# A change to a kernel

A Trainium2 kernel in raw Bass. Each change is traced through the code before it is run; then its result is given, and at the end why.

## The inputs

The reference program's inputs, by name, type and shape:

~~~text
x: float32 [16, 64, 512]
ctx_4096: float32 [16, 64, 512]
pos_BxS2: int32 [16, 64]
mask_BxSxS2_ik0: int32 [16, 64, 64]
L0_xattn_Wq: float32 [512, 4096]
L0_xattn_bq: float32 [4096]
L0_xattn_Wkv: float32 [512, 2048]
L0_xattn_bkv: float32 [2048]
L0_xattn_Wo: float32 [4096, 512]
L0_xattn_bo: float32 [512]
L0_ffn_W_base: float32 [512, 512]
L0_ffn_b_base: float32 [512]
L0_ffn_W_gate: float32 [8, 512]
L0_ffn_W_thr: float32 [1, 512]
L0_ffn_b_thr: float32 [1]
L0_ffn_A: float32 [8, 16, 512]
L0_ffn_B: float32 [8, 512, 16]
L1_xattn_Wq: float32 [512, 4096]
L1_xattn_Wk: float32 [512, 1024]
L1_xattn_Wv: float32 [512, 1024]
L1_xattn_Wo: float32 [4096, 512]
L1_ffn_W_res: float32 [16, 512]
L1_ffn_W_pre: float32 [4, 512]
L1_ffn_W_post: float32 [4, 512]
L1_ffn_H_res_base: float32 [4, 4]
L1_ffn_H_pre_base: float32 [4]
L1_ffn_H_post_base: float32 [4]
L1_ffn_gate: float32 [1]
L1_ffn_W_branch: float32 [128, 128]
~~~

## The kernel

This version passes the check below. Parts that the changes do not touch are left out, as marked.

~~~python
from contextlib import ExitStack
import numpy as np
import concourse.bass as bass
from concourse import mybir
ALU = mybir.AluOpType
ACT = mybir.ActivationFunctionType
AX = mybir.AxisListType
F32 = mybir.dt.float32
F32R = mybir.dt.float32r
I32 = mybir.dt.int32
U8 = mybir.dt.uint8
P = 128
B, S = 16, 64
D = 512
NT = B * S
TILES = NT // P
HALF = NT // 2
HT = TILES // 2
HB = B // 2
KC = D // P
GROUPS, GH, DH = 8, 4, 128
PAIRS = HB // 2
EXPERTS, RANK = 8, 16
STREAMS, CH = 4, 128
MAX_POS = 512
SCALE = 1.0 / float(np.sqrt(np.float32(DH)))
MASKED = float(np.float32(-1e9) * np.sqrt(np.float32(DH)))
LN_EPS = 1e-5
RMS_EPS = 1.1920929e-07
TAU = 0.1
DVE_TILES, ACT_TILES = 4, 3
SEGMENTS, ROUNDS, ROUND = 3, 4, 4
START_LEVELS, SEGMENT_LEVELS = 5, 3 + 6 * ROUNDS * ROUND
RING = 6
FFN0_SET = GROUPS
L1_SET = GROUPS + 1
def bass_two_layers(nc, x_in_ap, ctx_t, pos, mask, wq0, bqkv0, wkv0, wo0, bo0, wbase_t, bbase, gates_t,
                    b_thr, a_t, b_mat, wq1, wk1, wv1, wo1, mix_t, mix_base, gate, w_branch, tables, out):
    with ExitStack() as ctx:
        def sb(name, shape, dt=F32):
            return ctx.enter_context(nc.sbuf_tensor(name, shape, dt))
        def sem(name):
            return ctx.enter_context(nc.semaphore(name))
# ... lines 44 to 60 left out
        o_hi = sb("o_hi", [P, GH, HALF], F32R)
# ... lines 62 to 65 left out
        cos = sb("cos", [P, NT])
        sin = sb("sin", [P, NT])
# ... lines 68 to 84 left out
        ring = ctx.enter_context(nc.psum_tensor("ring", [P, RING, 512], F32))
        scores = ctx.enter_context(nc.psum_tensor("scores", [P, 2, 512], F32))
# ... lines 87 to 99 left out
        pos_order, onehot_ready, tables_ready = sem("pos_order"), sem("onehot_ready"), sem("tables_ready")
        tables_hi_done, tables_lo_done = sem("tables_hi_done"), sem("tables_lo_done")
        tables_out, mask_done = sem("tables_out"), sem("mask_done")
# ... lines 103 to 108 left out
        gate_exp_in, gate_exp_out, gate_wide, gate_wide_t, hw_ready, ffn_sum, ffn_added = [
            sem(n) for n in ("gate_exp_in", "gate_exp_out", "gate_wide", "gate_wide_t", "hw_ready", "ffn_sum", "ffn_added")]
# ... lines 111 to 120 left out
        att = [{n: sem(f"{n}{layer}") for n in (
            "scores_ready",
            "masked",
            "row_max",
            "shifted",
            "exp_done",
# ... lines 127 to 145 left out
        )} for layer in range(2)]
        def layer_of(a):
            return 1 if a is att[1] else 0
        def bank(s, j):
            return ring[:, (15 * (s % 2) + j) % RING, :]
        def tok(t):
            return slice(t * P, (t + 1) * P)
        def half(h):
            return slice(h * HALF, (h + 1) * HALF)
        def qk_done(a):
            return a["qk_out"] if layer_of(a) else a["qk_read"]
# ... lines 157 to 160 left out
        def by_seq(ap):
            return ap.rearrange("p (b s) -> p b s", s=S)
        def o_view(o, b):
            return o[:, :, tok(b)].rearrange("p h (b q) -> p b h q", b=2)
        tables_raw = probs[:].rearrange("p a b k -> p (a b k)")
        tables_hi, tables_lo = (w[:].rearrange("p h n -> p (h n)")[:, 0:KC * 2 * P] for w in (wo_hi, wo_lo))
        def one_hots(c):
            return (o_hi, o_lo)[c // 2][:, 2 * (c % 2):2 * (c % 2) + 2, :].rearrange("p a n -> p (a n)")
        table_bank = [ring[:, b, :] for b in (3, 4, 5, 1)]
        z_nat_of = [q, rot, q, rot, q, wo_raw, wq_raw, wo_raw]
        Z, T, K = (rot[:, 2, i * P:(i + 1) * P].rearrange("p (t i j) -> p t i j", i=STREAMS, j=STREAMS) for i in range(3))
        lse = rot[:, 3, 0:2 * TILES * STREAMS].rearrange("p (a t n) -> p a t n", a=2, n=STREAMS)
        fac = rot[:, 3, 64:64 + 2 * TILES * STREAMS].rearrange("p (a t n) -> p a t n", a=2, n=STREAMS)
        red = rot[:, 3, 128:128 + 2 * TILES * STREAMS].rearrange("p (a t n) -> p a t n", a=2, n=STREAMS)
        pool_terms = [rot[:, 0:2, :], probs[:].rearrange("p a b k -> p a (b k)")]
        def mix_term(i, j):
            return (cos, sin)[j // 2][:, half(j % 2)] if i % 2 else q[:, j, :]
        mix_bank = [ring[:, b, :] for b in (5, 0)]
        sum_bank = [ring[:, b, :] for b in (4, 5, 2)]
        def levels_done(c):
            return c * (2 * SEGMENT_LEVELS) + 2 * START_LEVELS
        def halves(ap, h):
            return ap[:, h * HT:(h + 1) * HT]
        def over_rows(ap):
            return ap.unsqueeze(2).broadcast_to([P, HT, STREAMS, STREAMS])
        def over_cols(ap):
            return ap.unsqueeze(3).broadcast_to([P, HT, STREAMS, STREAMS])
        def turned(ap):
            return ap.rearrange("p t i j -> p t j i")
# ... lines 190 to 199 left out
            def qkv_loads(layer):
                return ((wq_raw, wq_of[layer], D, wq_in, wq_lo_done),
                        (wk_raw, wk_of[layer], DH, wk_in, wk_lo_done),
                        (wv_raw, wv_of[layer], DH, wv_in, wv_lo_done))
            def load_w(raw, src, width, arrived, split, g, split_sets):
                if split_sets is not None:
                    sp.wait_ge(split, split_sets)
                sp.dma_start(raw[:], src[:, :, bass.ds(g * width, width)]).then_inc(arrived, 16)
            def load_qkv(layer, g, split_sets):
                for load in qkv_loads(layer):
                    load_w(*load, g, split_sets)
            def load_qk_bias(g):
                sp.dma_start(qk_bias[:], bqkv0[:, bass.ds(g * (GH + 2), GH + 1)]).then_inc(qk_bias_in, 16)
            def load_v_bias(g):
                sp.dma_start(v_bias[:], bqkv0[:, bass.ds(g * (GH + 2) + GH, 2)]).then_inc(v_bias_in, 16)
            def load_wo(layer, g):
                sp.dma_start(wo_raw[:], wo_of[layer][:, bass.ds(g, 1), :, :].rearrange("p a h n -> p (a h) n")).then_inc(wo_in, 16)
# ... lines 217 to 272 left out
        def _(pe):
            def split_product(dst, hi_a, lo_a, hi_b, lo_b, stop=True):
                n = len(hi_a)
                for c in range(n):
                    pe.matmul(dst, hi_a[c], hi_b[c], start=(c == 0), stop=False)
                    pe.matmul(dst, hi_a[c], lo_b[c], start=False, stop=False)
                    last = pe.matmul(dst, lo_a[c], hi_b[c], start=False, stop=stop and c == n - 1)
                return last
            def chunks(w, cols=slice(0, DH)):
                return [w[:, c, cols] for c in range(w.shape[1])]
            def norm_turn(m, tiles=range(HT)):
                for t in tiles:
                    pe.wait_ge(z_nat_ready, HT * m + t + 1)
                    if HT * m + t >= 2:
                        pe.wait_ge(z_split, HT * m + t - 1)
                    dst = scores[:, t % 2, :]
                    for c in range(KC):
                        last = pe.transpose(dst[:, tok(c)], z_nat_of[m][:, t, tok(c)], ident[:])
                    last.then_inc(zt_ready, 1)
            def project_qk(a, h, dst_of, new_set=None, previous=None, prologue=False):
                if new_set is not None and not prologue:
                    pe.wait_ge(wq_hi_done, new_set + 1)
                    pe.wait_ge(wq_lo_done, new_set + 1)
                for i in range(GH):
                    if prologue and i < GH - 1:
                        pe.wait_ge(wq_hi_part, (GH - 1) * layer_of(a) + i + 1)
                        pe.wait_ge(wq_lo_part, (GH - 1) * layer_of(a) + i + 1)
                    elif prologue:
                        pe.wait_ge(wq_hi_done, new_set + 1)
                        pe.wait_ge(wq_lo_done, new_set + 1)
                    if previous is not None and i >= 1:
                        pe.wait_ge(a["o_split"], previous + i)
                    split_product(dst_of(1 + i), chunks(wq_hi, tok(i)), chunks(wq_lo, tok(i)),
                                  chunks(z_hi, half(h)), chunks(z_lo, half(h))).then_inc(a["qk_ready"], 1)
                if prologue and layer_of(a):
                    norm_turn(5, (0, 1))
                if new_set is not None:
                    pe.wait_ge(wk_hi_done, new_set + 1)
                    pe.wait_ge(wk_lo_done, new_set + 1)
                    pe.wait_ge(ctx_lo_done, 1)
                if previous is not None:
                    pe.wait_ge(a["o_split"], previous + GH)
                split_product(dst_of(1 + GH), chunks(wk_hi), chunks(wk_lo),
                              chunks(ctx_hi, half(h)), chunks(ctx_lo, half(h))).then_inc(a["qk_ready"], 1)
            def project_out(a, dst_of, tiles=range(HT)):
                for i in tiles:
                    split_product(dst_of(7 + i), chunks(o_hi, tok(i)), chunks(o_lo, tok(i)),
                                  chunks(wo_hi, slice(0, D)), chunks(wo_lo, slice(0, D))).then_inc(a["op_ready"], 1)
            def step(a, g, h, first=False, last=False):
                s = g * 2 + h
                n = g + L1_SET * layer_of(a)
                def make_scores():
                    pe.wait_ge(qk_done(a), s * 5 + 5)
                    if first:
                        pe.wait_ge(z_split, HT * (4 * layer_of(a) + 2))
                    else:
                        pe.wait_ge(a["pt_split"], s * 4)
                    for hp in range(2):
                        for b in range(HB):
                            width = 2 * S if b < HB - 1 else S
                            mm = pe.matmul(scores[:, hp, b * S:b * S + width],
                                           q_by_seq[:, b, 2 * hp:2 * hp + 2, :].rearrange("p h s -> p (h s)"),
                                           k[:, b * S:b * S + width], start=True, stop=True)
                        mm.then_inc(a["scores_ready"], 1)
                if not first:
                    make_scores()
                if h == 0:
                    pe.wait_ge(wv_hi_done, n + 1)
                    pe.wait_ge(wv_lo_done, n + 1)
                if first:
                    pe.wait_ge(a["qk_read"], 3)
                elif not (isinstance(s, int) and s == 1):
                    pe.wait_ge(a["o_added"], s * 4 - 4)
                split_product(bank(h, 0), chunks(wv_hi), chunks(wv_lo),
                              chunks(ctx_hi, half(h)), chunks(ctx_lo, half(h))).then_inc(a["vt_ready"], 1)
                if first:
                    make_scores()
                    if not layer_of(a):
                        pe.wait_ge(tables_out, 4)
                        pe.wait_ge(ctx_lo_done, 2)
                if last:
                    pe.wait_ge(a["o_split"], s * 4)
                    pe.wait_ge(wo_hi_done, g + GROUPS * layer_of(a) + 1)
                    pe.wait_ge(wo_lo_done, g + GROUPS * layer_of(a) + 1)
                    project_out(a, lambda j: bank(h, j))
                else:
                    project_qk(a, 1 - h, lambda j: bank(h, j), new_set=(n + 1 if h else None),
                               previous=(None if first else s * 4 - 4))
                for hp in range(2):
                    pe.wait_ge(a["probs_ready"], s * 2 + hp + 1)
                    for b in range(PAIRS):
                        mm = pe.transpose(scores[:, hp, tok(b)],
                                          probs[:, hp, 2 * b:2 * b + 2, :].rearrange("p b k -> p (b k)"), ident[:])
                    mm.then_inc(a["pt_ready"], 1)
                pe.wait_ge(a["vt_out"], s + 1)
                for b in range(PAIRS):
                    mm = pe.transpose(bank(h, 6)[:, tok(b)], v_t[:, tok(b)], ident[:])
                mm.then_inc(a["vtr_ready"], 1)
                if not first and not last:
                    pe.wait_ge(a["o_split"], s * 4)
                    if h:
                        n_wo = g + GROUPS * layer_of(a)
                        pe.wait_ge(wo_hi_done, n_wo + 1)
                        pe.wait_ge(wo_lo_done, n_wo + 1)
                    pe.wait_ge(a["qk_read"], s * 5 + 5 + GH)
                    project_out(a, lambda j: bank(h, j), (0, 1))
                if not last:
                    pe.wait_ge(a["qk_read"], s * 5 + 10)
                pe.wait_ge(a["v_split"], s + 1)
                for b in range(PAIRS):
                    if b % 2 == 0:
                        pe.wait_ge(a["pt_split"], s * 4 + b + 2)
                    if b >= 2 and not first:
                        pe.wait_ge(a["o_added"], s * 4 - 4 + b - 1)
                    dst = bank(h, 11 + b)
                    pe.matmul(dst, v_hi[:, b, :], probs_t_hi[:, b, :, :], start=True, stop=False)
                    pe.matmul(dst, v_hi[:, b, :], probs_t_lo[:, b % 2, :, :], start=False, stop=False)
                    pe.matmul(dst, v_lo[:, b, :], probs_t_hi[:, b, :, :], start=False, stop=True).then_inc(a["pv_ready"], 1)
                    if b == 1 and not first and not last:
                        project_out(a, lambda j: bank(h, j), (2, 3))
            def look_up_tables():
                pe.wait_ge(att[0]["qk_read"], GH)
                pe.wait_ge(tables_lo_done, 1)
                for c in range(KC):
                    pe.wait_ge(onehot_ready, c + 1)
                    for i, dst in enumerate(table_bank):
                        cols = slice((2 * c + i // 2) * P, (2 * c + i // 2 + 1) * P)
                        pe.matmul(dst, tables_hi[:, cols], one_hots(c)[:, half(i % 2)], start=(c == 0), stop=False)
                        mm = pe.matmul(dst, tables_lo[:, cols], one_hots(c)[:, half(i % 2)], start=False, stop=(c == KC - 1))
                mm.then_inc(tables_ready, 1)
            def attention(layer):
                a = att[layer]
                if not layer:
                    norm_turn(0)
                pe.wait_ge(z_split, HT * (4 * layer + 1))
                project_qk(a, 0, lambda j: bank(1, j), new_set=L1_SET * layer, prologue=True)
                if layer:
                    norm_turn(5, (2, 3))
                else:
                    norm_turn(1)
                    look_up_tables()
                pe.wait_ge(zeros_made, 2)
                step(a, 0, 0, first=True)
                step(a, 0, 1)
                with pe.Fori(1, GROUPS - 1) as g:
                    step(a, g, 0)
                    step(a, g, 1)
                step(a, GROUPS - 1, 0)
                step(a, GROUPS - 1, 1, last=True)
                m = 4 * layer + 2
                norm_turn(m, (0, 1))
                pe.wait_ge(a["o_split"], 8 * GROUPS)
                pe.wait_ge(a["o_added"], 8 * GROUPS - 4)
                project_out(a, lambda j: bank(0, j), (0, 1))
                norm_turn(m, (2, 3))
                project_out(a, lambda j: bank(0, j), (2, 3))
            pe.wait_ge(ident_made, 2)
            attention(0)
            base_bank = [ring[:, b, :] for b in (4, 5, 0, 1)]
            for h in range(2):
                def base(tiles):
                    for t in tiles:
                        if h:
                            pe.wait_ge(ffn_added, t + 1)
                        mm = split_product(base_bank[t], chunks(z_hi, tok(HT * h + t)), chunks(z_lo, tok(HT * h + t)),
                                           chunks(wq_hi, slice(0, D)), chunks(wq_lo, slice(0, D)), stop=False)
                    return mm
                pe.wait_ge(z_split, HT * (3 + h))
                if h == 0:
                    pe.wait_ge(wk_lo_done, FFN0_SET + 1)
                    pe.wait_ge(wv_lo_done, FFN0_SET + 1)
                    pe.wait_ge(att[0]["o_added"], 8 * GROUPS - 1)
                else:
                    pe.wait_ge(hw_ready, 1)
# ... lines 447 to 452 left out
                if h == 0:
                    pe.wait_ge(att[0]["o_added"], 8 * GROUPS)
                base((0, 1))
                pe.wait_ge(ffn_hg_out, 2 * h + 2)
                for t in range(HT):
                    mm = pe.transpose(ring[:, 3, tok(t)], v_t[:, tok(t)], ident[:])
                mm.then_inc(gate_cols, 1)
                norm_turn(3 + h, (0, 1))
                base((2, 3)).then_inc(base_done, 1)
                pe.wait_ge(gate_wide, h + 1)
                for t in range(HT):
                    mm = pe.transpose(ring[:, 2, tok(t)], gate_wide_sb[:, t, :], ident[:])
                mm.then_inc(gate_wide_t, 1)
                norm_turn(3 + h, (2, 3))
                pe.wait_ge(hw_ready, h + 1)
                pe.wait_ge(wo_in, 16 * (FFN0_SET + 1))
                for t in range(HT):
                    pe.matmul(base_bank[t], rot[:, 0, tok(t)], wo_raw[:, 0, :], start=False, stop=True)\
                        .then_inc(ffn_sum, 1)
            pe.wait_ge(ffn_added, TILES)
            attention(1)
            for h in range(2):
                if h:
                    norm_turn(7)
                pe.wait_ge(z_split, HT * (7 + h))
                if h == 0:
# ... lines 479 to 481 left out
                pe.wait_ge(mix_out, h + 1)
                pe.wait_ge(att[1]["o_added"], 8 * GROUPS - 3 + h)
                for t in range(HT):
                    mm = pe.transpose(ring[:, 1 + h, tok(t)], (k, v_t)[h][:, tok(t)], ident[:])
                mm.then_inc(mix_cols, 1)
            for h in range(2):
                pe.wait_ge(pre_sum, 3 * h + 3)
                for t in range(HT):
                    mm = pe.transpose(ring[:, 2 + h, tok(t)], rot[:, h, tok(t)], ident[:])
                mm.then_inc(pre_t_ready, 1)
                pe.wait_ge(pre_t_out, h + 1)
                pe.wait_ge(wk_in, 16 * (L1_SET + GROUPS + 1))
                for t in range(HT):
                    mm = pe.matmul(ring[:, h, tok(t)], cos[:, tok(HT * h + t)], wk_raw[:, 0, :], start=True, stop=True)
                mm.then_inc(y_ready, 1)
            for i in range(ACT_TILES):
                for j in range(STREAMS):
# ... lines 499 to 502 left out
        def _(act):
            def norm_root(m):
                act.wait_ge(var_ready, m + 1)
                act.activation(rstd[:], rstd[:], ACT.Sqrt).then_inc(std_ready, 1)
            def norm_hi(m):
                for t in range(HT):
                    act.wait_ge(zt_ready, HT * m + t + 1)
                    act.activation(z_hi[:, :, tok(HT * (m % 2) + t)],
                                   scores[:, t % 2, :].rearrange("p (c n) -> p c n", c=KC), ACT.Copy)\
                        .then_inc(z_hi_ready, 1)
            def split_wq_hi_parts(loads):
                act.wait_ge(wq_in, loads * 16)
                for i in range(GH):
                    act.activation(wq_hi[:, :, tok(i)], wq_raw[:, :, tok(i)], ACT.Copy)\
                        .then_inc(wq_hi_done if i == GH - 1 else wq_hi_part, 1)
            def split_hi(raw, hi, arrived, loads, done):
                act.wait_ge(arrived, loads * 16)
                act.activation(hi[:], raw[:], ACT.Copy).then_inc(done, 1)
            def copy_qk(a, g, idx, parity):
                act.wait_ge(qk_bias_in, g * 16 + 16)
                for i in range(5):
                    act.wait_ge(a["qk_ready"], idx + i + 1)
                    src = bank(parity, 1 + i)
                    if i < GH:
                        act.activation(q_by_seq[:, :, i, :], by_seq(src), ACT.Identity, bias=qk_bias[:, i:i + 1])\
                            .then_inc(a["qk_read"], 1)
                    else:
                        act.activation(k[:], src, ACT.Identity, bias=qk_bias[:, GH:GH + 1]).then_inc(a["qk_read"], 1)
            def step(a, g, h, last=False):
                s = g * 2 + h
                n = g + L1_SET * layer_of(a)
                n_wo = g + GROUPS * layer_of(a)
                for hp in range(2):
                    act.wait_ge(a["shifted"], s * 2 + hp + 1)
                    act.activation(probs[:, hp], probs[:, hp], ACT.Exp, scale=SCALE).then_inc(a["exp_done"], 1)
                act.wait_ge(a["vt_ready"], s + 1)
                if layer_of(a):
                    act.activation(v_t[:], bank(h, 0), ACT.Copy).then_inc(a["vt_out"], 1)
                else:
                    act.wait_ge(v_bias_in, g * 16 + 16)
                    act.activation(v_t[:], bank(h, 0), ACT.Identity, bias=v_bias[:, 1:2]).then_inc(a["vt_out"], 1)
                if last and not layer_of(a):
                    split_hi(wq_raw, wq_hi, wq_in, FFN0_SET + 1, wq_hi_done)
                    split_hi(wk_raw, wk_hi, wk_in, FFN0_SET + 1, wk_hi_done)
                if last:
                    split_hi(wv_raw, wv_hi, wv_in, n + 2, wv_hi_done)
                if not layer_of(a) and not last:
                    copy_qk(a, g + h, s * 5 + 5, h)
                act.wait_ge(a["pt_ready"], s * 2 + 2)
                for second in range(2):
                    rows = slice(S * second, S * second + S)
                    act.activation(probs_t_hi[rows, :, second, :].rearrange("p b (a n) -> p b a n", a=2),
                                   scores[rows, :, :].rearrange("p a (b n) -> p b a n", b=PAIRS),
                                   ACT.Copy).then_inc(a["pt_hi_ready"], 1)
                act.wait_ge(a["vtr_ready"], s + 1)
                act.activation(v_hi[:], bank(h, 6).rearrange("p (b n) -> p b n", b=PAIRS), ACT.Copy).then_inc(a["v_hi_ready"], 1)
                if not last:
                    if h == 0:
                        if not (isinstance(g, int) and g == GROUPS - 1):
                            act.wait_ge(a["qk_ready"], s * 5 + 10)
                            split_hi(wq_raw, wq_hi, wq_in, n + 2, wq_hi_done)
                            split_hi(wk_raw, wk_hi, wk_in, n + 2, wk_hi_done)
                    else:
                        split_hi(wv_raw, wv_hi, wv_in, n + 2, wv_hi_done)
                for b in range(PAIRS):
                    if last and b == 2:
                        norm_root(4 * layer_of(a) + 2)
                    act.wait_ge(a["pv_ready"], s * 4 + b + 1)
                    act.activation(o_view(o_hi, b), bank(h, 11 + b).rearrange("p (b h q) -> p b h q", b=2, h=GH), ACT.Copy)\
                        .then_inc(a["o_hi_ready"], 1)
                if h == 0:
                    split_hi(wo_raw, wo_hi, wo_in, n_wo + 1 + layer_of(a), wo_hi_done)
            def attention(layer):
                a = att[layer]
                if layer:
                    act.wait_ge(base_done, 2)
                    split_wq_hi_parts(L1_SET + 1)
                    split_hi(wk_raw, wk_hi, wk_in, L1_SET + 1, wk_hi_done)
                    split_hi(wv_raw, wv_hi, wv_in, L1_SET + 1, wv_hi_done)
                    norm_root(5)
                else:
                    norm_root(0)
                    split_wq_hi_parts(1)
                    norm_hi(0)
                    split_hi(wk_raw, wk_hi, wk_in, 1, wk_hi_done)
                    act.wait_ge(ctx_in[0], 16)
                    act.activation(ctx_hi[:, :, half(0)], rot[:], ACT.Copy).then_inc(ctx_hi_done, 1)
                    act.wait_ge(tables_in, 16)
                    act.activation(tables_hi, tables_raw, ACT.Copy).then_inc(tables_hi_done, 1)
                    split_hi(wv_raw, wv_hi, wv_in, 1, wv_hi_done)
                    act.wait_ge(ctx_in[1], 16)
                    act.activation(ctx_hi[:, :, half(1)], wo_raw[:], ACT.Copy).then_inc(ctx_hi_done, 1)
                    norm_root(1)
                    copy_qk(a, 0, 0, 1)
                norm_hi(4 * layer + 1)
                if not layer:
                    act.wait_ge(tables_ready, 1)
                    for i in range(4):
                        act.activation((cos, sin)[i // 2][:, half(i % 2)], table_bank[i], ACT.Copy).then_inc(tables_out, 1)
                    act.wait_ge(bias_added, TILES)
                step(a, 0, 0)
                step(a, 0, 1)
                with act.Fori(1, GROUPS - 1) as g:
                    step(a, g, 0)
                    step(a, g, 1)
                step(a, GROUPS - 1, 0)
                step(a, GROUPS - 1, 1, last=True)
# ... lines 610 to 616 left out
            for h in range(2):
                for i, dst in enumerate((k, v_t)):
                    act.wait_ge(ffn_hg_ready, 2 * h + i + 1)
                    act.activation(dst[:], ring[:, 2 + i, :], ACT.Copy).then_inc(ffn_hg_out, 1)
                act.wait_ge(gate_exp_in, h + 1)
                act.activation(gate_w[:], gate_w[:], ACT.Exp).then_inc(gate_exp_out, 1)
# ... lines 623 to 626 left out
            def squares(h):
                for t in range(HT * h, HT * h + HT):
                    if t >= 1:
                        act.wait_ge(sq_done, t)
                    act.activation(probs[:].rearrange("p a b k -> p (a b k)")[:, (t % 2) * D:(t % 2 + 1) * D],
                                   (wq_raw, wo_raw)[h][:, t % HT, :], ACT.Square,
                                   accum_out=rms[:, t:t + 1]).then_inc(sq_done, 1)
            def mix_logits_out(h):
                act.wait_ge(mix_ready, h + 1)
                act.activation((k, v_t)[h][:], mix_bank[h], ACT.Copy).then_inc(mix_out, 1)
# ... lines 637 to 650 left out
            def mixed_out(i):
                act.wait_ge(act_sum, i + 1)
                act.activation(x[:, DVE_TILES + i, :], sum_bank[i], ACT.Copy).then_inc(act_mixed, 1)
            def exp_k(h):
                return act.activation(halves(K, h), halves(T, h), ACT.Exp)
# ... lines 656 to 663 left out
            def refresh(c):
                for h in range(2):
                    act.wait_ge(sink_order, levels_done(c) - 1 + h)
                    f = fac[:, :, h * HT:(h + 1) * HT]
                    act.activation(f, f, ACT.Ln).then_inc(sink_from_act, 1)
                for h in range(2):
                    act.wait_ge(sink_to_act, 8 + c * 2 + h + 1)
                    exp_k(h).then_inc(sink_from_act, 1)
# ... lines 672 to 694 left out
            def split_lo(raw, hi, lo, hi_done, sets, done):
                pool.wait_ge(hi_done, sets)
                pool.tensor_tensor(lo[:], raw[:], hi[:], ALU.subtract).then_inc(done, 1)
            def split_wq_lo_parts(sets):
                for i in range(GH):
                    if i < GH - 1:
                        pool.wait_ge(wq_hi_part, (GH - 1) * (sets > 1) + i + 1)
                    else:
                        pool.wait_ge(wq_hi_done, sets)
                    pool.tensor_tensor(wq_lo[:, :, tok(i)], wq_raw[:, :, tok(i)], wq_hi[:, :, tok(i)], ALU.subtract)\
                        .then_inc(wq_lo_done if i == GH - 1 else wq_lo_part, 1)
            def add_bias(m):
                for t in range(HT):
                    tile = HT * (m % 2) + t
                    pool.wait_ge(z_nat_ready, HT * m + t + 1)
                    pool.tensor_tensor(x[:, tile, :], x[:, tile, :], bias_rows[m // 2], ALU.add).then_inc(bias_added, 1)
            def turn_add(a, idx, parity):
                for i in range(5):
                    b = (parity + i) % 2
                    pool.wait_ge(a["qk_read"], idx + i + 1)
                    pool.tensor_tensor(q_by_seq[:, :, i, :] if i < GH else by_seq(k[:]),
                                       by_seq(rot[:, b, :]), by_seq(rot[:, 2 + b, :]), ALU.add)\
                        .then_inc(a["qk_out"], 1)
            def step(a, g, h, last=False):
                s = g * 2 + h
                n = g + L1_SET * layer_of(a)
                n_wo = g + GROUPS * layer_of(a)
                if last:
                    pool.wait_ge(wv_lo_done, n + 1)
                    pool.memset(wv_raw[:], 0.0).then_inc(pads_made, 1)
                for hp in range(2):
                    pool.wait_ge(a["row_inv"], s * 2 + hp + 1)
                    pool.tensor_tensor(probs[:, hp], probs[:, hp],
                                       row_inv_sb[:, hp, :].unsqueeze(2).broadcast_to([P, HB, S]), ALU.mult)\
                        .then_inc(a["probs_ready"], 1)
                if layer_of(a) and not last:
                    turn_add(a, s * 5 + 5, 1 - h)
                if not last:
                    if h == 0:
                        if not (isinstance(g, int) and g == GROUPS - 1):
                            split_lo(wq_raw, wq_hi, wq_lo, wq_hi_done, n + 2, wq_lo_done)
                            split_lo(wk_raw, wk_hi, wk_lo, wk_hi_done, n + 2, wk_lo_done)
                    else:
                        split_lo(wv_raw, wv_hi, wv_lo, wv_hi_done, n + 2, wv_lo_done)
                if last and not layer_of(a):
                    split_lo(wq_raw, wq_hi, wq_lo, wq_hi_done, FFN0_SET + 1, wq_lo_done)
                    split_lo(wk_raw, wk_hi, wk_lo, wk_hi_done, FFN0_SET + 1, wk_lo_done)
                if last:
                    split_lo(wv_raw, wv_hi, wv_lo, wv_hi_done, n + 2, wv_lo_done)
                if h == 0:
                    split_lo(wo_raw, wo_hi, wo_lo, wo_hi_done, n_wo + 1, wo_lo_done)
            def attention(layer):
                a = att[layer]
                if layer:
                    turn_add(a, 0, 0)
                step(a, 0, 0)
                step(a, 0, 1)
                with pool.Fori(1, GROUPS - 1) as g:
                    step(a, g, 0)
                    step(a, g, 1)
                step(a, GROUPS - 1, 0)
                step(a, GROUPS - 1, 1, last=True)
# ... lines 757 to 821 left out
        def _(dve):
            def norm_stats(m, t):
                tile = HT * (m % 2) + t
                if m and t == 0:
                    dve.wait_ge(norm_order, (2 * HT + 1) * m)
                    dve.wait_ge(z_nat_ready, HT * m)
                if m < 2:
                    dve.wait_ge(x_in[m % 2], 16)
                elif m in (4, 5):
                    dve.wait_ge(ffn_added, tile + 1)
                else:
                    dve.wait_ge(att[m // 4]["o_added"], 8 * GROUPS - 2 * HT + tile + 1)
                dve.bn_stats(stats[:, t, :], x[:, tile, :]).then_inc(norm_order, 1)
            def norm_finish(m):
                base = (2 * HT + 1) * m
                if m == 6:
                    dve.wait_ge(wq_lo_done, L1_SET + GROUPS)
                if m == 7:
                    dve.wait_ge(wo_lo_done, 2 * GROUPS)
                for t in range(HT):
                    dve.wait_ge(norm_order, base + t + 1)
                    dve.bn_aggr(mean_var[:, t, :], stats[:, t, :]).then_inc(norm_order, 1)
                dve.wait_ge(norm_order, base + 2 * HT)
                dve.tensor_scalar(rstd[:], mean_var[:, :, 1], LN_EPS, None, ALU.add).then_inc(var_ready, 1)
                dve.wait_ge(std_ready, m + 1)
                dve.reciprocal(rstd[:], rstd[:]).then_inc(norm_order, 1)
                dve.wait_ge(norm_order, base + 2 * HT + 1)
                for t in range(HT):
                    dve.tensor_scalar(z_nat_of[m][:, t, :], x[:, HT * (m % 2) + t, :], mean_var[:, t, 0:1], rstd[:, t:t + 1],
                                      ALU.subtract, ALU.mult).then_inc(z_nat_ready, 1)
            def norm_nat(m):
                for t in range(HT):
                    norm_stats(m, t)
                norm_finish(m)
            def norm_lo(m, tiles=range(HT)):
                for t in tiles:
                    dve.wait_ge(z_hi_ready, HT * m + t + 1)
                    cols = tok(HT * (m % 2) + t)
                    dve.tensor_tensor(z_lo[:, :, cols], scores[:, t % 2, :].rearrange("p (c n) -> p c n", c=KC),
                                      z_hi[:, :, cols], ALU.subtract).then_inc(z_split, 1)
            def turn_qk(a, idx, parity_bank, parity, h, products=range(5)):
                for i in products:
                    b = (parity + i) % 2
                    src = bank(parity_bank, 1 + i)
                    dve.wait_ge(a["qk_ready"], idx + i + 1)
                    if not (isinstance(idx, int) and idx + i < 2):
                        dve.wait_ge(a["qk_out"], idx + i - 1)
                    dve.tensor_tensor(rot[:, b, :], src, cos[:, half(h)], ALU.mult)
                    dve.tensor_tensor(rot[0:64, 2 + b, :], src[64:128, :], sin[64:128, half(h)], ALU.mult)
                    dve.tensor_tensor(rot[64:128, 2 + b, :], src[0:64, :], sin[0:64, half(h)], ALU.mult)\
                        .then_inc(a["qk_read"], 1)
            def add_out(a, s, h_prev, tiles=range(HT), norm=None):
                for i in tiles:
                    tile = HT * h_prev + i
                    dve.wait_ge(a["op_ready"], s * 4 - 4 + i + 1)
                    dve.tensor_tensor(x[:, tile, :], bank(1 - h_prev, 7 + i), x[:, tile, :], ALU.add).then_inc(a["o_added"], 1)
                    if norm is not None:
                        norm_stats(norm, i)
            def step(a, g, h, first=False, last=False):
                s = g * 2 + h
                for hp in range(2):
                    dve.wait_ge(a["scores_ready"], s * 2 + hp + 1)
                    if layer_of(a):
                        dve.memset(row_max_sb[:, hp, :], 0.0)
                        dve.copy_predicated(scores[:, hp, :], masked_out[:, h * HB:(h + 1) * HB, :].rearrange("p b k -> p (b k)"),
                                            masked_value[:].broadcast_to([P, HB * S])).then_inc(a["masked"], 1)
                        dve.wait_ge(a["masked"], s * 2 + hp + 1)
                    dve.tensor_reduce(row_max_sb[:, hp, :], scores[:, hp, :].rearrange("p (b k) -> p b k", k=S), AX.X, ALU.max)\
                        .then_inc(a["row_max"], 1)
                for hp in range(2):
                    dve.wait_ge(a["row_max"], s * 2 + hp + 1)
                    if not first:
                        dve.wait_ge(a["pt_ready"], s * 2)
                    dve.tensor_tensor(probs[:, hp], scores[:, hp, :].rearrange("p (b k) -> p b k", k=S),
                                      row_max_sb[:, hp, :].unsqueeze(2).broadcast_to([P, HB, S]), ALU.subtract)\
                        .then_inc(a["shifted"], 1)
                for hp in range(2):
                    dve.wait_ge(a["exp_done"], s * 2 + hp + 1)
                    dve.tensor_reduce(row_sum_sb[:, hp, :], probs[:, hp], AX.X, ALU.add).then_inc(a["row_sum"], 1)
                for hp in range(2):
                    dve.wait_ge(a["row_sum"], s * 2 + hp + 1)
                    if not first:
                        dve.wait_ge(a["probs_ready"], s * 2)
                    dve.reciprocal(row_inv_sb[:, hp, :], row_sum_sb[:, hp, :]).then_inc(a["row_inv"], 1)
                if layer_of(a) and not last:
                    turn_qk(a, s * 5 + 5, h, 1 - h, 1 - h)
                if last:
                    add_out(a, s, 0, norm=4 * layer_of(a) + 2)
                def probs_t_low(two):
                    for second in range(2):
                        rows = slice(S * second, S * second + S)
                        dve.wait_ge(a["pt_hi_ready"], s * 2 + second + 1)
                        dve.tensor_tensor(probs_t_lo[rows, :, second, :].rearrange("p b (a n) -> p b a n", a=2),
                                          scores[rows, :, two * 2 * P:(two + 1) * 2 * P].rearrange("p a (b n) -> p b a n", b=2),
                                          probs_t_hi[rows, 2 * two:2 * two + 2, second, :].rearrange("p b (a n) -> p b a n", a=2),
                                          ALU.subtract).then_inc(a["pt_split"], 1)
                def o_low(pairs):
                    for b in pairs:
                        dve.wait_ge(a["o_hi_ready"], s * 4 + b + 1)
                        dve.tensor_tensor(o_view(o_lo, b), bank(h, 11 + b).rearrange("p (b h q) -> p b h q", b=2, h=GH),
                                          o_view(o_hi, b), ALU.subtract).then_inc(a["o_split"], 1)
                probs_t_low(0)
                dve.wait_ge(a["v_hi_ready"], s + 1)
                dve.tensor_tensor(v_lo[:], bank(h, 6).rearrange("p (b n) -> p b n", b=PAIRS), v_hi[:], ALU.subtract)\
                    .then_inc(a["v_split"], 1)
                if not first and not last:
                    add_out(a, s, 1 - h, (0, 1))
                dve.wait_ge(a["pv_ready"], s * 4 + 2)
                probs_t_low(1)
                if last:
                    norm_finish(4 * layer_of(a) + 2)
                o_low((0, 1))
                if not first and not last:
                    add_out(a, s, 1 - h, (2, 3))
                o_low((2, 3))
            def attention(layer):
                a = att[layer]
                if layer:
                    turn_qk(a, 0, 1, 0, 0, (0, 1, 2, 3))
                    norm_lo(5, (0, 1))
                    turn_qk(a, 0, 1, 0, 0, (4,))
                    norm_lo(5, (2, 3))
                else:
                    norm_nat(0)
                    norm_lo(0)
                    clamp_positions()
                    split_ctx_lo(0)
                    make_one_hots()
                    norm_nat(1)
                    norm_lo(1)
                    split_ctx_lo(1)
                    dve.wait_ge(mask_in, 32)
                    dve.tensor_scalar(masked_out[:], probs[:].bitcast(I32).rearrange("p a b k -> p (a b) k"), 0, None,
                                      ALU.is_equal).then_inc(mask_done, 1)
                dve.wait_ge(mask_done, 2)
                step(a, 0, 0, first=True)
                if not layer:
                    dve.wait_ge(bias_added, TILES)
                step(a, 0, 1)
                with dve.Fori(1, GROUPS - 1) as g:
                    step(a, g, 0)
                    step(a, g, 1)
                step(a, GROUPS - 1, 0)
                step(a, GROUPS - 1, 1, last=True)
                for tiles in ((0, 1), (2, 3)):
                    norm_lo(4 * layer + 2, tiles)
                    add_out(a, 2 * GROUPS, 1, tiles, norm=4 * layer + 3)
                norm_finish(4 * layer + 3)
            def make_one_hots():
                dve.wait_ge(pos_order, 4)
                dve.wait_ge(ident_made, 1)
                for c in range(KC):
                    dve.tensor_scalar(one_hots(c), sin[:], pos_col[:, c:c + 1], None, ALU.is_equal).then_inc(onehot_ready, 1)
            def clamp_positions():
                dve.wait_ge(pos_in, 16)
                dve.tensor_copy(sin[:], cos[:].bitcast(I32)).then_inc(pos_order, 1)
                dve.wait_ge(pos_order, 1)
                dve.tensor_scalar(cos[:], sin[:], 0.0, float(MAX_POS), ALU.is_lt, ALU.mult).then_inc(pos_order, 1)
                dve.wait_ge(pos_order, 2)
                dve.tensor_tensor(sin[:], sin[:], cos[:], ALU.add).then_inc(pos_order, 1)
                dve.wait_ge(pos_order, 3)
                dve.tensor_scalar(sin[:], sin[:], 0.0, float(MAX_POS - 1), ALU.max, ALU.min).then_inc(pos_order, 1)
            def split_ctx_lo(h):
                raw = wo_raw[:] if h else rot[:]
                dve.wait_ge(ctx_hi_done, h + 1)
                dve.tensor_tensor(ctx_lo[:, :, half(h)], raw, ctx_hi[:, :, half(h)], ALU.subtract).then_inc(ctx_lo_done, 1)
            dve.memset(masked_value[:], MASKED).then_inc(mask_done, 1)
            attention(0)
# ... lines 990 to 993 left out
                def over_experts(ap):
                    return ap.broadcast_to([P, HT, EXPERTS])
# ... lines 996 to 1079 left out
            def level(after, levels, done, build):
                for h in range(2):
                    dve.wait_ge(after, levels * 2 - 1 + h)
                    build(h).then_inc(done, 1)
# ... lines 1084 to 1146 left out
def rotary_tables():
    inv = (np.float32(1.0) / np.float32(10000.0) ** (np.arange(0, DH, 2, dtype=np.float32) / np.float32(DH))).astype(np.float32)
    angle = np.arange(MAX_POS, dtype=np.float32)[:, None] * inv[None, :]
    c, s = np.cos(angle).astype(np.float32), np.sin(angle).astype(np.float32)
    return np.ascontiguousarray(np.concatenate([c, c, s, -s], axis=1))
def kernel(**inputs):
# ... lines 1153 to 1178 left out
    args = [nc.dram_tensor(name, v.shape, mybir.dt.from_np(v.dtype), kind="ExternalInput").ap() for name, v in arrays.items()]
    out = nc.dram_tensor("out_x", (NT, D), F32, kind="ExternalOutput").ap()
# ... lines 1181 to 1184 left out
~~~

## The check

Each version is built for the chip and then run in the instruction-level simulator with its race detector on. The run must end, and the outputs must be finite and agree with the reference within bounds. A version can fail by a data race, a semaphore race, a deadlock, NaN or inf, wrong values, a read of memory that it has not written, or a refusal by the build. The simulator fills memory that was never written with NaN and refuses most reads of bytes that still belong to an earlier tile.

## Change 1, to the kernel above

~~~diff
--- before.py
+++ after.py
@@ -166,7 +166,7 @@
         tables_hi, tables_lo = (w[:].rearrange("p h n -> p (h n)")[:, 0:KC * 2 * P] for w in (wo_hi, wo_lo))
         def one_hots(c):
             return (o_hi, o_lo)[c // 2][:, 2 * (c % 2):2 * (c % 2) + 2, :].rearrange("p a n -> p (a n)")
-        table_bank = [ring[:, b, :] for b in (3, 4, 5, 1)]
+        table_bank = [ring[:, b, :] for b in (1, 2, 3, 4)]
         z_nat_of = [q, rot, q, rot, q, wo_raw, wq_raw, wo_raw]
         Z, T, K = (rot[:, 2, i * P:(i + 1) * P].rearrange("p (t i j) -> p t i j", i=STREAMS, j=STREAMS) for i in range(3))
         lse = rot[:, 3, 0:2 * TILES * STREAMS].rearrange("p (a t n) -> p a t n", a=2, n=STREAMS)
@@ -294,6 +294,8 @@
                     pe.wait_ge(wq_hi_done, new_set + 1)
                     pe.wait_ge(wq_lo_done, new_set + 1)
                 for i in range(GH):
+                    if prologue and layer_of(a):
+                        pe.wait_ge(ffn_added, HT + i + 1)
                     if prologue and i < GH - 1:
                         pe.wait_ge(wq_hi_part, (GH - 1) * layer_of(a) + i + 1)
                         pe.wait_ge(wq_lo_part, (GH - 1) * layer_of(a) + i + 1)
@@ -318,9 +320,20 @@
                 for i in tiles:
                     split_product(dst_of(7 + i), chunks(o_hi, tok(i)), chunks(o_lo, tok(i)),
                                   chunks(wo_hi, slice(0, D)), chunks(wo_lo, slice(0, D))).then_inc(a["op_ready"], 1)
+            def look_up_tables(part):
+                pe.wait_ge(tables_lo_done, 1)
+                for c in range(KC):
+                    pe.wait_ge(onehot_ready, c + 1)
+                    for i in range(2):
+                        dst = table_bank[2 * part + i]
+                        cols = slice((2 * c + part) * P, (2 * c + part + 1) * P)
+                        pe.matmul(dst, tables_hi[:, cols], one_hots(c)[:, half(i)], start=(c == 0), stop=False)
+                        mm = pe.matmul(dst, tables_lo[:, cols], one_hots(c)[:, half(i)], start=False, stop=(c == KC - 1))
+                mm.then_inc(tables_ready, 1)
             def step(a, g, h, first=False, last=False):
                 s = g * 2 + h
                 n = g + L1_SET * layer_of(a)
+                tables_too = first and not layer_of(a)
                 def make_scores():
                     pe.wait_ge(qk_done(a), s * 5 + 5)
                     if first:
@@ -343,18 +356,19 @@
                     pe.wait_ge(a["qk_read"], 3)
                 elif not (isinstance(s, int) and s == 1):
                     pe.wait_ge(a["o_added"], s * 4 - 4)
+                elif not layer_of(a):
+                    pe.wait_ge(tables_out, 4)
                 split_product(bank(h, 0), chunks(wv_hi), chunks(wv_lo),
                               chunks(ctx_hi, half(h)), chunks(ctx_lo, half(h))).then_inc(a["vt_ready"], 1)
                 if first:
                     make_scores()
                     if not layer_of(a):
-                        pe.wait_ge(tables_out, 4)
                         pe.wait_ge(ctx_lo_done, 2)
                 if last:
                     pe.wait_ge(a["o_split"], s * 4)
                     pe.wait_ge(wo_hi_done, g + GROUPS * layer_of(a) + 1)
                     pe.wait_ge(wo_lo_done, g + GROUPS * layer_of(a) + 1)
-                    project_out(a, lambda j: bank(h, j))
+                    project_out(a, lambda j: bank(h, j), (0, 1))
                 else:
                     project_qk(a, 1 - h, lambda j: bank(h, j), new_set=(n + 1 if h else None),
                                previous=(None if first else s * 4 - 4))
@@ -376,8 +390,12 @@
                         pe.wait_ge(wo_lo_done, n_wo + 1)
                     pe.wait_ge(a["qk_read"], s * 5 + 5 + GH)
                     project_out(a, lambda j: bank(h, j), (0, 1))
+                if last:
+                    project_out(a, lambda j: bank(h, j), (2,))
                 if not last:
                     pe.wait_ge(a["qk_read"], s * 5 + 10)
+                if tables_too:
+                    look_up_tables(0)
                 pe.wait_ge(a["v_split"], s + 1)
                 for b in range(PAIRS):
                     if b % 2 == 0:
@@ -388,18 +406,11 @@
                     pe.matmul(dst, v_hi[:, b, :], probs_t_hi[:, b, :, :], start=True, stop=False)
                     pe.matmul(dst, v_hi[:, b, :], probs_t_lo[:, b % 2, :, :], start=False, stop=False)
                     pe.matmul(dst, v_lo[:, b, :], probs_t_hi[:, b, :, :], start=False, stop=True).then_inc(a["pv_ready"], 1)
-                    if b == 1 and not first and not last:
-                        project_out(a, lambda j: bank(h, j), (2, 3))
-            def look_up_tables():
-                pe.wait_ge(att[0]["qk_read"], GH)
-                pe.wait_ge(tables_lo_done, 1)
-                for c in range(KC):
-                    pe.wait_ge(onehot_ready, c + 1)
-                    for i, dst in enumerate(table_bank):
-                        cols = slice((2 * c + i // 2) * P, (2 * c + i // 2 + 1) * P)
-                        pe.matmul(dst, tables_hi[:, cols], one_hots(c)[:, half(i % 2)], start=(c == 0), stop=False)
-                        mm = pe.matmul(dst, tables_lo[:, cols], one_hots(c)[:, half(i % 2)], start=False, stop=(c == KC - 1))
-                mm.then_inc(tables_ready, 1)
+                    if b == 1 and not first:
+                        project_out(a, lambda j: bank(h, j), (3,) if last else (2, 3))
+                    if b == 1 and tables_too:
+                        look_up_tables(1)
+                        pe.wait_ge(tables_out, 2)
             def attention(layer):
                 a = att[layer]
                 if not layer:
@@ -410,7 +421,6 @@
                     norm_turn(5, (2, 3))
                 else:
                     norm_turn(1)
-                    look_up_tables()
                 pe.wait_ge(zeros_made, 2)
                 step(a, 0, 0, first=True)
                 step(a, 0, 1)
@@ -420,12 +430,14 @@
                 step(a, GROUPS - 1, 0)
                 step(a, GROUPS - 1, 1, last=True)
                 m = 4 * layer + 2
+                pe.wait_ge(a["o_split"], 8 * GROUPS - 2)
+                pe.wait_ge(a["o_added"], 8 * GROUPS - 4)
+                project_out(a, lambda j: bank(0, j), (0, 1))
                 norm_turn(m, (0, 1))
                 pe.wait_ge(a["o_split"], 8 * GROUPS)
-                pe.wait_ge(a["o_added"], 8 * GROUPS - 4)
-                project_out(a, lambda j: bank(0, j), (0, 1))
+                project_out(a, lambda j: bank(0, j), (2,))
                 norm_turn(m, (2, 3))
-                project_out(a, lambda j: bank(0, j), (2, 3))
+                project_out(a, lambda j: bank(0, j), (3,))
             pe.wait_ge(ident_made, 2)
             attention(0)
             base_bank = [ring[:, b, :] for b in (4, 5, 0, 1)]
@@ -469,7 +481,6 @@
                 for t in range(HT):
                     pe.matmul(base_bank[t], rot[:, 0, tok(t)], wo_raw[:, 0, :], start=False, stop=True)\
                         .then_inc(ffn_sum, 1)
-            pe.wait_ge(ffn_added, TILES)
             attention(1)
             for h in range(2):
                 if h:
@@ -528,7 +539,11 @@
                             .then_inc(a["qk_read"], 1)
                     else:
                         act.activation(k[:], src, ACT.Identity, bias=qk_bias[:, GH:GH + 1]).then_inc(a["qk_read"], 1)
-            def step(a, g, h, last=False):
+            def tables_result(part):
+                act.wait_ge(tables_ready, part + 1)
+                for i in range(2):
+                    act.activation((cos, sin)[part][:, half(i)], table_bank[2 * part + i], ACT.Copy).then_inc(tables_out, 1)
+            def step(a, g, h, first=False, last=False):
                 s = g * 2 + h
                 n = g + L1_SET * layer_of(a)
                 n_wo = g + GROUPS * layer_of(a)
@@ -556,6 +571,9 @@
                                    ACT.Copy).then_inc(a["pt_hi_ready"], 1)
                 act.wait_ge(a["vtr_ready"], s + 1)
                 act.activation(v_hi[:], bank(h, 6).rearrange("p (b n) -> p b n", b=PAIRS), ACT.Copy).then_inc(a["v_hi_ready"], 1)
+                tables_too = first and not layer_of(a)
+                if tables_too:
+                    tables_result(0)
                 if not last:
                     if h == 0:
                         if not (isinstance(g, int) and g == GROUPS - 1):
@@ -567,6 +585,8 @@
                 for b in range(PAIRS):
                     if last and b == 2:
                         norm_root(4 * layer_of(a) + 2)
+                    if tables_too and b == 2:
+                        tables_result(1)
                     act.wait_ge(a["pv_ready"], s * 4 + b + 1)
                     act.activation(o_view(o_hi, b), bank(h, 11 + b).rearrange("p (b h q) -> p b h q", b=2, h=GH), ACT.Copy)\
                         .then_inc(a["o_hi_ready"], 1)
@@ -596,11 +616,8 @@
                     copy_qk(a, 0, 0, 1)
                 norm_hi(4 * layer + 1)
                 if not layer:
-                    act.wait_ge(tables_ready, 1)
-                    for i in range(4):
-                        act.activation((cos, sin)[i // 2][:, half(i % 2)], table_bank[i], ACT.Copy).then_inc(tables_out, 1)
                     act.wait_ge(bias_added, TILES)
-                step(a, 0, 0)
+                step(a, 0, 0, first=True)
                 step(a, 0, 1)
                 with act.Fori(1, GROUPS - 1) as g:
                     step(a, g, 0)
@@ -906,7 +923,7 @@
                 if layer_of(a) and not last:
                     turn_qk(a, s * 5 + 5, h, 1 - h, 1 - h)
                 if last:
-                    add_out(a, s, 0, norm=4 * layer_of(a) + 2)
+                    add_out(a, s, 0, (0, 1), norm=4 * layer_of(a) + 2)
                 def probs_t_low(two):
                     for second in range(2):
                         rows = slice(S * second, S * second + S)
@@ -924,13 +941,16 @@
                 dve.wait_ge(a["v_hi_ready"], s + 1)
                 dve.tensor_tensor(v_lo[:], bank(h, 6).rearrange("p (b n) -> p b n", b=PAIRS), v_hi[:], ALU.subtract)\
                     .then_inc(a["v_split"], 1)
-                if not first and not last:
+                if last:
+                    add_out(a, s, 0, (2,), norm=4 * layer_of(a) + 2)
+                elif not first:
                     add_out(a, s, 1 - h, (0, 1))
                 dve.wait_ge(a["pv_ready"], s * 4 + 2)
                 probs_t_low(1)
+                o_low((0, 1))
                 if last:
+                    add_out(a, s, 0, (3,), norm=4 * layer_of(a) + 2)
                     norm_finish(4 * layer_of(a) + 2)
-                o_low((0, 1))
                 if not first and not last:
                     add_out(a, s, 1 - h, (2, 3))
                 o_low((2, 3))
@@ -963,9 +983,9 @@
                     step(a, g, 1)
                 step(a, GROUPS - 1, 0)
                 step(a, GROUPS - 1, 1, last=True)
-                for tiles in ((0, 1), (2, 3)):
-                    norm_lo(4 * layer + 2, tiles)
-                    add_out(a, 2 * GROUPS, 1, tiles, norm=4 * layer + 3)
+                for projected, turned_tiles in (((0, 1), (0, 1)), ((2,), (2, 3)), ((3,), ())):
+                    add_out(a, 2 * GROUPS, 1, projected, norm=4 * layer + 3)
+                    norm_lo(4 * layer + 2, turned_tiles)
                 norm_finish(4 * layer + 3)
             def make_one_hots():
                 dve.wait_ge(pos_order, 4)
~~~

### Trace

1. Hunks in order:
- `table_bank` becomes ring banks (1, 2, 3, 4), from (3, 4, 5, 1).
- The layer 1 prologue waits for `ffn_added >= HT + i + 1` per product.
- `look_up_tables(part)` becomes two halves, moved above `step`. It reads `tables_hi`, `tables_lo` and `one_hots`, and increments `tables_ready` once per part.
- PE `step`: `tables_out >= 4` moves to s = 1. The last step's output projection is split (0,1), (2), (3). Part 0 goes before the pv loop, part 1 after b = 1, followed by `tables_out >= 2`.
- The old lookup, its call, and `pe.wait_ge(ffn_added, TILES)` are removed. The attention tail is reordered.
- ACT: `tables_result(part)` runs after `v_hi`, and before b = 2.
- DVE: the last step's `add_out` is split, `o_low((0, 1))` moves earlier, and the tail is reordered.

2. Bank map from `(15 * (s % 2) + j) % RING`. Even s: vt 0, qk 1 to 5, vtr 0, op 1, 2, 3, 4, pv 5, 0, 1, 2. Odd s: vt 3, qk 4, 5, 0, 1, 2, vtr 3, op 4, 5, 0, 1, pv 2, 3, 4, 5.

3. Are banks 1 and 2 free for part 0? At s = 0 they held products 0 and 1 of the next projection. `pe.wait_ge(a["qk_read"], s * 5 + 10)` stands just before, so all five reads are finished, banks 3 and 4 included. The first projection into 1..5 follows `make_scores`, whose `qk_done >= 5` covers the prologue's banks.

4. Do the table results leave their banks in time? pv b = 0, 1 use 5 and 0. pv b = 2, 3 use 1 and 2, after `pe.wait_ge(tables_out, 2)`. Part 1 sits in 3 and 4. At s = 1, vt goes to bank 3; the branch for s == 1 reaches `elif not layer_of(a): pe.wait_ge(tables_out, 4)`. The PSUM side is ordered.

5. Do the waits form a cycle? ACT at s = 0: exp, vt, `copy_qk`, pt, `v_hi`, then `tables_ready >= 1`. PE reaches part 0 after `qk_read >= 10`, which ACT has already given. Then ACT splits wq and wk for set 2, whose loads are in SP code that is left out (lines 217 to 272). No cycle shows in the printed lines. Part 1 comes before PE's wait for `tables_out >= 2`, which part 0's copies supply.

6. What does part 1 read, and who else writes it? The operand is `one_hots(c)[:, half(i)]`, with `one_hots(c)` equal to `(o_hi, o_lo)[c // 2][:, 2 * (c % 2):...]`. So c = 0, i = 0 reads `o_hi[:, 0, 0:512]`, c = 0, i = 1 reads `o_hi[:, 1, 0:512]`, and c = 1 reads rows 2 and 3. c = 2, 3 read all of `o_lo`. Every byte of both buffers is read by part 1, just as part 0 read it.

7. Who writes `o_hi` at s = 0? ACT's loop: `act.wait_ge(a["pv_ready"], s * 4 + b + 1)`, then `act.activation(o_view(o_hi, b), ...)`. For b = 0 the wait is `pv_ready >= 1`, and `o_view` covers `o_hi[:, 0:4, 0:128]`. The pv matmul of b = 0 gives that increment; part 1 is issued on PE only after the pv of b = 1. `tables_result(1)`, which would wait for `tables_ready >= 2`, stands at b == 2, after the writes for b = 0 and b = 1.

8. Could some other wait hold ACT back? Before b = 0 ACT has waited for `tables_ready >= 1`, meaning part 0 only, and for loads and `pv_ready`. None depends on part 1. After `pv_ready` 1, columns 0..127 of all four rows are overwritten with attention output; after 2, columns 128..255. PE may at the same time be in pv b = 1 or in part 1's matmuls reading those columns. Nothing orders that read with the write. The engines run independently apart from semaphores, as the Trainium skill's architecture overview states.

9. And `o_lo`? DVE: `probs_t_low(1)` after `pv_ready >= 2`, then `o_low((0, 1))` on `o_hi_ready >= 1`, writing `o_lo[:, :, 0:128]`, while part 1 reads `o_lo` for c = 2 and 3. That is unordered too. In the version before, the whole lookup preceded `step(a, 0, 0)` in PE order, so the first `pv_ready` came after it and ordered both writes; the move took that cover away.

10. Do the tables themselves survive? `wo_hi` is rewritten at the end of ACT's h == 0 step, after `tables_result(1)` waited for `tables_ready` 2. `wo_lo` waits for `wo_hi_done`. `sin` is overwritten only after part 1, whose `onehot_ready >= 4` shows DVE's reads of it finished. These close.

11. Layer 1 prologue: `base_bank` is (4, 5, 0, 1), the qk targets are `bank(1, 1..4)` = 4, 5, 0, 1. The waits 5, 6, 7, 8 match tile by tile. K goes to bank 2, whose gate transposes precede `hw_ready` 2; the consumers are partly in lines left out.

12. Last step, s = 15: projections 0, 1 to banks 4, 5, projection 2 to bank 0, projection 3 to bank 1. pv b = 2 in bank 4 waits for `o_added >= 57`, b = 3 in bank 5 for 58; DVE's early `add_out (0, 1)` supplies both. Projection 3 reads `o_hi` tok(3), and ACT rewrites it only after pv b = 3, later on PE. `norm_root` before b = 2 needs `add_out (3,)`, which needs only pv b = 1 and `o_low((0, 1))`: no cycle.

13. Tail: `o_split >= 62` frees pv banks 2 and 3 and completes `o_hi`/`o_lo` tok(0), tok(1). `o_added >= 60` frees bank 1. Projections go to 1, 2, 3, then 4 after `o_split >= 64`. DVE adds (0, 1) before `norm_lo`, in the same order PE produces them. This holds.

14. Weighing: the fault of steps 7 to 9 is present in layer 0's first step on every schedule, since no semaphore links part 1's reads of `o_hi` and `o_lo` to the writes for b = 0 and 1. Corrupt one-hots would also spoil `sin` for layer 1, but that shows only later, in values. The forecast is a data race in SBUF, PE reading `o_hi` against ACT writing it, with DVE on `o_lo` beside it.

Verdict before the run: it fails with a data race (chance of passing: 4 in 100).

### Result

The version failed with a data race.

~~~text
RaceCondition: Single-core race (core 0)
WRITE(o_hi) without proper synchronization with prior op READ(o_hi) which is PE instruction #216, but this WRITE is only synchronized with PE instructions through #211.
Prior Instruction I-449 :  PE Matmult out=[dt.float32@ring_set+1536:[[3072, 128], [1, 512]]] in=[dt.float32r@o_hi_set:[[2048, 128], [1, 512]], dt.float32r@wo_lo_set+128:[[2048, 128], [1, 128]]] start_tensor_calc=False stop_tensor_calc=False tile_size=(128, 128) tile_position=(0, 0) 
Current Instruction I-3120 : ACT Activation wait:S[pv_ready0]>=1 out=[dt.float32r@o_hi_set:[[2048, 128], [64, 2], [512, 4], [1, 64]]] in=[dt.float32@ring_set+2560:[[3072, 128], [1, 512]], 0, 1, 0] func=ActivationFunctionType.Copy  update:S[o_hi_ready0]++1
~~~

## Trying a fix

Step 7 found it: PE #216 is part 1's `tables_lo` matmul (`wo_lo` at 128, bank 3), and `pv_ready0 >= 1` covers only #211, pv b = 0. ACT needs `tables_ready >= 2` before b = 0; `o_hi_ready` then also orders step 9's `o_lo` writes.

~~~diff
--- before.py
+++ after.py
@@ -586,5 +586,5 @@
                     if last and b == 2:
                         norm_root(4 * layer_of(a) + 2)
-                    if tables_too and b == 2:
+                    if tables_too and b == 0:
                         tables_result(1)
                     act.wait_ge(a["pv_ready"], s * 4 + b + 1)
~~~

ACT now passes `tables_ready >= 2` before its first `o_hi` write, and DVE reaches `o_lo` only through `o_hi_ready`. The new risk is a cycle: part 1 follows pv b = 0 and 1, which need `v_split` and `pt_split` 2, none of them behind these `o_hi` writes, and their banks 5 and 0 are not table banks. What remains is a fault hidden in the last step, the tail, the layer 1 prologue or left-out lines; the printed counts there agree. Chance of passing: 88 in 100.

The patched version passed the check.

The pass confirms the race's cure and shows no second fault in the simulator; the patched version was not run on a chip. The patch gives up the overlap of ACT's b = 0 and 1 `o_hi` copies with part 1. Calling `look_up_tables(1)` right after `look_up_tables(0)` would also put the reads before `pv_ready`, at the cost of part 1's later place (not run). No run tested the change's other hunks alone.

## Why change 1 failed

The rule, from the Trainium skill's architecture overview, is that engines run unordered unless a semaphore orders them; here ACT's write had to wait for part 1's last read of `o_hi`. Before the change, the whole lookup preceded the first step in PE's queue, so any `pv_ready` already stood behind those reads. On a chip the copy could replace one-hot columns still to be read, spoiling `sin` (not run).

The trace in hindsight. The forecast was right. Steps 6 to 8 decided it, and the message names that pair.

Step 13 names `o_split >= 64` for bank 4 alone; in the code the projection into bank 3 follows that wait too.

Step 9's `o_lo` race is real in the code but not in the message. Steps 5 and 11 rested partly on left-out lines. The pass of the patched version settles for the simulator the doubts of those two steps.

To carry over. When reads of a shared buffer move later in an engine's program, check that the buffer's next writers on other engines are still ordered, directly or through other waits, after the last read of the bytes they write. An increment that the reading engine gives before that read does not order them.
